# Starting credit of one on five loop semaphores (den_done, o_copied, rden_done, l_act, l_dve) and the matching wait thresholds across PE, ScalarE, VectorE and GpSimd

A Trainium2 kernel in raw Bass, reviewed for correctness before it was run.

## The reference

~~~python
import numpy as np
import jax
import jax.numpy as jnp
def _softmax(x, axis=-1):
    return jax.nn.softmax(x, axis=axis)
def _gelu(x):
    return jax.nn.gelu(x, approximate=True)
def _silu(x):
    return jax.nn.silu(x)
def _sigmoid(x):
    return jax.nn.sigmoid(x)
def _layernorm(x, axis=-1, eps=1e-5):
    m = jnp.mean(x, axis=axis, keepdims=True)
    v = jnp.var(x, axis=axis, keepdims=True)
    return (x - m) / jnp.sqrt(v + eps)
def _scatter_add(tgt, idx, src, axis=0):
    return tgt.at[idx].add(src)
def _segment_sum(src, seg, n):
    return jax.ops.segment_sum(src, seg, n)
kernel_name = 'mk_conv_preact_d2_conv_nchw384_ee4bc8'
def setup_inputs(seed: int = 0):
    np.random.seed(seed)
    _w = jnp.asarray
    def _rec_inputs():
        import jax
        import jax.numpy as jnp
        _gk = jax.random.key(seed)
        x = -0.0001538 + 1 * jax.random.normal(jax.random.fold_in(_gk, 1), (16, 384, 32, 32), jnp.float32)
        return x
    x = _rec_inputs()
    def _L0_conv_setup():
        import jax, jax.numpy as jnp
        import numpy as np
        DIM = 384
        DIM_HEAD = 32
        NUM_HEAD = DIM // DIM_HEAD
        SCALE = DIM_HEAD ** (-0.5)
        key = jax.random.key(seed)
        k1, k2, k3, k4 = jax.random.split(key, 4)
        x = jax.random.normal(k1, (16, DIM, 32, 32), dtype=jnp.float32)
        qkv_w = jax.random.normal(k2, (3 * DIM, DIM), dtype=jnp.float32) * DIM ** (-0.5)
        proj_w = jax.random.normal(k3, (DIM, DIM), dtype=jnp.float32) * DIM ** (-0.5)
        proj_b = jax.random.normal(k4, (DIM,), dtype=jnp.float32) * 0.01
        return {'x': x, 'qkv_w': qkv_w, 'proj_w': proj_w, 'proj_b': proj_b}
    _L0_conv_all = _L0_conv_setup()
    _L0_conv_in = {k: v for k, v in _L0_conv_all.items() if k in ('qkv_w', 'proj_w', 'proj_b', )}
    del _L0_conv_all
    def _L1_conv_setup():
        import jax, jax.numpy as jnp
        import numpy as np
        HEADS = 8
        HEAD_DIM = 48
        FOLD = 2
        PROP = 4
        EPS = 1e-12
        def _fold(t, f):
            b, c, Wd, Hd = t.shape
            w, h = (Wd // f, Hd // f)
            t = t.reshape(b, c, f, w, f, h).transpose(0, 2, 4, 1, 3, 5)
            return t.reshape(b * f * f, c, w, h)
        def _unfold(t, f):
            bff, c, w, h = t.shape
            b = bff // (f * f)
            t = t.reshape(b, f, f, c, w, h).transpose(0, 3, 1, 4, 2, 5)
            return t.reshape(b, c, f * w, f * h)
        def _adaptive_avg_pool(t, pw, ph):
            b, c, w, h = t.shape
            return t.reshape(b, c, pw, w // pw, ph, h // ph).mean(axis=(3, 5))
        key = jax.random.key(seed)
        ks = jax.random.split(key, 6)
        B, C, H, W = (32, 384, 56, 56)
        D = HEADS * HEAD_DIM
        return {'x': jax.random.normal(ks[0], (B, C, H, W), jnp.float32), 'Wf': jax.random.normal(ks[1], (D, C), jnp.float32) * 0.02, 'bf': jnp.zeros((D,), jnp.float32), 'Wv': jax.random.normal(ks[2], (D, C), jnp.float32) * 0.02, 'bv': jnp.zeros((D,), jnp.float32), 'Wp': jax.random.normal(ks[3], (C, D), jnp.float32) * 0.02, 'bp': jnp.zeros((C,), jnp.float32), 'sim_alpha': jnp.ones((1,), jnp.float32), 'sim_beta': jnp.zeros((1,), jnp.float32)}
    _L1_conv_all = _L1_conv_setup()
    _L1_conv_in = {k: v for k, v in _L1_conv_all.items() if k in ('Wf', 'bf', 'Wv', 'bv', 'Wp', 'bp', 'sim_alpha', 'sim_beta', )}
    del _L1_conv_all
    return {
        "x": x,
        "L0_conv_qkv_w": _L0_conv_in["qkv_w"],
        "L0_conv_proj_w": _L0_conv_in["proj_w"],
        "L0_conv_proj_b": _L0_conv_in["proj_b"],
        "L1_conv_Wf": _L1_conv_in["Wf"],
        "L1_conv_bf": _L1_conv_in["bf"],
        "L1_conv_Wv": _L1_conv_in["Wv"],
        "L1_conv_bv": _L1_conv_in["bv"],
        "L1_conv_Wp": _L1_conv_in["Wp"],
        "L1_conv_bp": _L1_conv_in["bp"],
        "L1_conv_sim_alpha": _L1_conv_in["sim_alpha"],
        "L1_conv_sim_beta": _L1_conv_in["sim_beta"],
    }
def reference(x, L0_conv_qkv_w, L0_conv_proj_w, L0_conv_proj_b, L1_conv_Wf, L1_conv_bf, L1_conv_Wv, L1_conv_bv, L1_conv_Wp, L1_conv_bp, L1_conv_sim_alpha, L1_conv_sim_beta):
    import jax
    import jax.numpy as jnp
    def _L0_conv_ref(x, qkv_w, proj_w, proj_b):
        import jax, jax.numpy as jnp
        import numpy as np
        DIM = 384
        DIM_HEAD = 32
        NUM_HEAD = DIM // DIM_HEAD
        SCALE = DIM_HEAD ** (-0.5)
        B, C, H, W = x.shape
        N = H * W
        xt = x.reshape(B, C, N).transpose(0, 2, 1)
        qkv = jnp.einsum('bnc,oc->bno', xt, qkv_w)
        qkv = qkv.reshape(B, N, 3, NUM_HEAD, DIM_HEAD).transpose(2, 0, 3, 1, 4)
        q, k, v = (qkv[0], qkv[1], qkv[2])
        attn = jnp.einsum('bhnd,bhmd->bhnm', q, k) * SCALE
        attn = jax.nn.softmax(attn, axis=-1)
        out = jnp.einsum('bhnm,bhmd->bhnd', attn, v)
        out = out.transpose(0, 2, 1, 3).reshape(B, N, C)
        out = jnp.einsum('bnc,oc->bno', out, proj_w) + proj_b
        return out.transpose(0, 2, 1).reshape(B, C, H, W)
    def _L1_conv_ref(x, Wf, bf, Wv, bv, Wp, bp, sim_alpha, sim_beta):
        import jax, jax.numpy as jnp
        import numpy as np
        HEADS = 8
        HEAD_DIM = 48
        FOLD = 2
        PROP = 4
        EPS = 1e-12
        def _fold(t, f):
            b, c, Wd, Hd = t.shape
            w, h = (Wd // f, Hd // f)
            t = t.reshape(b, c, f, w, f, h).transpose(0, 2, 4, 1, 3, 5)
            return t.reshape(b * f * f, c, w, h)
        def _unfold(t, f):
            bff, c, w, h = t.shape
            b = bff // (f * f)
            t = t.reshape(b, f, f, c, w, h).transpose(0, 3, 1, 4, 2, 5)
            return t.reshape(b, c, f * w, f * h)
        def _adaptive_avg_pool(t, pw, ph):
            b, c, w, h = t.shape
            return t.reshape(b, c, pw, w // pw, ph, h // ph).mean(axis=(3, 5))
        v = jnp.einsum('bchw,dc->bdhw', x, Wv) + bv[None, :, None, None]
        f = jnp.einsum('bchw,dc->bdhw', x, Wf) + bf[None, :, None, None]
        def split_heads(t):
            b, d, w, h = t.shape
            return t.reshape(b * HEADS, d // HEADS, w, h)
        f = _fold(split_heads(f), FOLD)
        v = _fold(split_heads(v), FOLD)
        b, c, w, h = f.shape
        centers = _adaptive_avg_pool(f, PROP, PROP)
        vc = _adaptive_avg_pool(v, PROP, PROP).reshape(b, c, -1).transpose(0, 2, 1)
        cen = centers.reshape(b, c, -1).transpose(0, 2, 1)
        tok = f.reshape(b, c, -1).transpose(0, 2, 1)
        cen_n = cen / jnp.maximum(jnp.linalg.norm(cen, axis=-1, keepdims=True), EPS)
        tok_n = tok / jnp.maximum(jnp.linalg.norm(tok, axis=-1, keepdims=True), EPS)
        sim = jax.nn.sigmoid(sim_beta + sim_alpha * jnp.einsum('bmc,bnc->bmn', cen_n, tok_n))
        idx = jnp.argmax(sim, axis=1)
        mask = jax.nn.one_hot(idx, sim.shape[1], dtype=sim.dtype).transpose(0, 2, 1)
        sim = sim * mask
        v2 = v.reshape(b, c, -1).transpose(0, 2, 1)
        agg = (jnp.einsum('bmn,bnc->bmc', sim, v2) + vc) / (sim.sum(-1, keepdims=True) + 1.0)
        out = jnp.einsum('bmn,bmc->bnc', sim, agg)
        out = out.transpose(0, 2, 1).reshape(b, c, w, h)
        out = _unfold(out, FOLD)
        be, _, W2, H2 = out.shape
        out = out.reshape(be // HEADS, HEADS * c, W2, H2)
        out = jnp.einsum('bdhw,od->bohw', out, Wp) + bp[None, :, None, None]
        return out
    def _gn(v, G=32, eps=1e-5):
        B_, C_, H_, W_ = v.shape
        g = v.reshape(B_, G, C_ // G, H_, W_)
        m = jnp.mean(g, axis=(2, 3, 4), keepdims=True)
        s = jnp.var(g, axis=(2, 3, 4), keepdims=True)
        return ((g - m) / jnp.sqrt(s + eps)).reshape(v.shape)
    def _ln_c(v, eps=1e-6):
        m = jnp.mean(v, axis=1, keepdims=True)
        s = jnp.var(v, axis=1, keepdims=True)
        return (v - m) / jnp.sqrt(s + eps)
    def _ln_t(v, eps=1e-5):
        m = jnp.mean(v, axis=-1, keepdims=True)
        s = jnp.var(v, axis=-1, keepdims=True)
        return (v - m) / jnp.sqrt(s + eps)
    def _to_tokens(v):
        B_, C_, H_, W_ = v.shape
        return v.reshape(B_, C_, H_ * W_).transpose(0, 2, 1)
    def _from_tokens(t, like):
        B_, C_, H_, W_ = like.shape
        return t.transpose(0, 2, 1).reshape(B_, C_, H_, W_)
    x = x + _L0_conv_ref(_gn(x), L0_conv_qkv_w, L0_conv_proj_w, L0_conv_proj_b)
    x = x + _L1_conv_ref(_gn(x), L1_conv_Wf, L1_conv_bf, L1_conv_Wv, L1_conv_bv, L1_conv_Wp, L1_conv_bp, L1_conv_sim_alpha, L1_conv_sim_beta)
    return x
_drawn_inputs = setup_inputs
def setup_inputs(seed=0):
    import zlib
    import numpy as np
    out = dict(_drawn_inputs(seed))
    spreads = {'L1_conv_bf': (0.0, 0.768), 'L1_conv_bv': (0.0, 0.342), 'L1_conv_bp': (0.0, 0.1)}
    factors = {'L0_conv_proj_b': 6.136, 'L1_conv_Wf': 2.702}
    for name, (base, spread) in spreads.items():
        noise = np.random.default_rng([zlib.crc32(name.encode()), seed]).standard_normal(out[name].shape)
        drawn = base * np.exp(spread * noise) if base else spread * noise
        out[name] = jnp.asarray(drawn.astype(out[name].dtype))
    for name, factor in factors.items():
        out[name] = (out[name] * factor).astype(out[name].dtype)
    return out
~~~

## The kernel before

This version passed the check below.

Parts that the change does not touch are left out, as marked.

~~~python
from contextlib import ExitStack
import concourse.bass as bass
from concourse import mybir
P = 128
C, KC = 384, 3
N = 1024
HEADS0, DH0 = 12, 32
GROUPS, HPG = 3, 4
HEADS1, DH1 = 8, 48
QUADS, QT = 4, 256
CENT = 16
HM = HEADS1 * CENT
STEPS = 16
SCALE0 = float(DH0) ** -0.5
GN_GROUPS, GN_EPS = 32, 1e-5
NORM_EPS2 = 1e-24
VW = C + 1
KROWS = 98
C_ID, C_GA, C_BD, C_MD, C_SEL, C_W16, C_ONE, C_NH = 0, 128, 224, 608, 632, 1144, 1160, 1288
C_COLS = 1289
def work_items():
    at = [[] for _ in range(GROUPS * STEPS + 1)]
# ... lines 23 to 39 left out
WORK = work_items()
WORK_N = sum(map(len, WORK))
PRE_WORK = ([("gs1", 0), ("gs2", 0)] + [("qk", c) for c in range(4)] + [("v", t) for t in range(8)]
            + [("max", m) for m in range(32)] + [("nm", 0)] + [("max", m) for m in range(32, 64)]
            + [("nm", 1)] + [("qk1", c) for c in range(4)])
PRE_N = len(PRE_WORK)
assert WORK_N % 2 == 0 and PRE_N % 2 == 0
def layer1_items():
# ... lines 48 to 54 left out
    for t in range(8):
# ... lines 56 to 58 left out
        if t == 4:
            out += [("gc", 0, 3, "D")]
        if t in (5, 6, 7):
            out += [("G", t - 5, 2 + (t - 5) % 2, "A")]
    out += [("num", 0, 0, "D"), ("num", 1, 1, "D"), ("agg", 0, 2, "D"), ("sT", 0, 6, "A")]
    for q in range(QUADS):
        out += [("aT", q, 6 + q % 2, "A")]
        if q + 2 < QUADS:
            out += [("num", q + 2, q % 2, "D")]
        out += [("MT", q, 2 + q % 2, "A")]
        if q + 1 < QUADS:
            out += [("agg", q + 1, 2 + (q + 1) % 2, "D")]
# ... lines 71 to 73 left out
    return out
L1 = layer1_items()
L1_AT = {(k, i): n for n, (k, i, _, _) in enumerate(L1)}
L1_N = len(L1)
L1_D = sum(w == "D" for _, _, _, w in L1)
L1_A = L1_N - L1_D
def freed_before(n):
    bank = L1[n][2]
    for m in range(n - 1, -1, -1):
        if L1[m][2] == bank:
            who = L1[m][3]
            return who, sum(w == who for _, _, _, w in L1[:m + 1])
    return None, 0
def act_items(kind, i):
    return sum(w == "A" for _, _, _, w in L1[:L1_AT[kind, i] + 1])
def conv_kernel(nc, samples, x, qkv_t, proj_t, proj_b, wf_t, wf_n, bf, wv_t, bv, wp_t, bp, alpha, beta, consts, y):
    f32, f32r = mybir.dt.float32, mybir.dt.float32r
    ALU, ACT, AX = mybir.AluOpType, mybir.ActivationFunctionType, mybir.AxisListType
    ctx = ExitStack()
    with ctx:
        def sb(name, shape, dt=f32):
            return ctx.enter_context(nc.sbuf_tensor(name, shape, dt))
        def sem(name):
            return ctx.enter_context(nc.semaphore(name))
# ... lines 98 to 164 left out
        bank = [ctx.enter_context(nc.psum_tensor(f"bank{i}", [P, 2 if i in (0, 2) else 1, 512], f32))
# ... lines 166 to 177 left out
        sum_done = sem("sum_done")
        den_done = sem("den_done")
        o_copied = sem("o_copied")
        rden_done = sem("rden_done")
        ao_done = sem("ao_done")
        work_ready = sem("work_ready")
# ... lines 184 to 197 left out
        l_ready = sem("l_ready")
        l_act = sem("l_act")
        l_dve = sem("l_dve")
        xn1_ready = sem("xn1_ready")
        pxn_ready = sem("pxn_ready")
# ... lines 203 to 217 left out
        PAIRS = samples // 2
        UNIT_TILES = 2 * STEPS
# ... lines 220 to 286 left out
        def _(pe):
# ... lines 288 to 300 left out
                    last = mm(out[:, 0:C], xn[:, k, t * P:t * P + P], wqkv[:, k, 2 * C:3 * C],
                              start=(k == 0), stop=(k == KC - 1))
                return last
            def group_stats(out):
                for k in range(KC):
                    last = mm(out[64:96, 0:2], grp_avg[:, k, :], mv[:, k, :], start=(k == 0), stop=(k == KC - 1))
                return last
            def group_back(out):
                for k in range(KC):
                    last = mm(out[:, 2 * k:2 * k + 2], grp_back[:, k, :], gst[64:96, 0:2], start=True, stop=True)
                return last
            def max_rows(out):
                return nc.tensor.transpose(out[0:16, 0:P], nmx[:, :], ident)
            pe.sem_inc(pv_done, 3)
            pe.wait_ge(const_in, 16 * 20)
            pe.wait_ge(const_done, 1)
            for i, (kind, a) in enumerate(PRE_WORK):
                out = work[i % 2]
                pe.wait_ge(work_free, i + 1)
                if kind == "gs1":
                    pe.wait_ge(mv_ready, 1)
                    group_stats(out).then_inc(work_ready, 1)
                elif kind == "gs2":
                    pe.wait_ge(gb_ready, 1)
                    group_back(out).then_inc(work_ready, 1)
                elif kind in ("qk", "qk1"):
                    if a == 0:
                        pe.wait_ge(xn_ready, 1)
                    qk_chunk(kind == "qk1", a, out).then_inc(work_ready, 1)
                elif kind == "v":
                    value_tile(a, out).then_inc(work_ready, 1)
                elif kind == "max":
                    if a in (0, 8, 16, 24):
                        pe.wait_ge(stack_in[a // 8], 96)
                    max_tile(a, 0, out).then_inc(work_ready, 1)
                else:
                    pe.wait_ge(negmax, a + 1)
                    max_rows(out).then_inc(work_ready, 1)
            pe.wait_ge(v0_ready, 8)
            with pe.Fori(0, PAIRS) as it:
                for j in range(2):
                    def count(per, n):
                        return it * (2 * per) + (j * per + n)
                    pe.wait_ge(l_act, count(L1_A, 0))
                    pe.wait_ge(l_dve, count(L1_D, 0))
                    done = 0
                    for S in range(GROUPS * STEPS + 4):
                        g, s = divmod(S, STEPS)
                        half, kb = divmod(s, 8)
                        u = 3 * j + g
                        items = list(WORK[S]) if S < len(WORK) else []
                        def work_item():
                            nonlocal done
                            if not items:
                                return
                            kind, a = items.pop(0)
                            i = done
                            done += 1
                            out = work[i % 2]
# ... lines 360 to 381 left out
                                    pe.wait_ge(nm_in, count(6 * 32, 32 * (2 * g + half + 1)))
                                pe.wait_ge(exp_done, count(96, t + 1))
                                for e in range(2):
                                    h = 2 * p + e
                                    last = mm(score[p][:, e, :], ks[0:KROWS, u % 2, h, kb * P:kb * P + P],
                                              qs[0:KROWS, u % 2, half, h, :],
                                              start=True, stop=True)
                                last.then_inc(score_ready, 1)
                            work_item()
                        work_item()
                        if 1 <= S <= GROUPS * STEPS:
                            T = S - 1
                            tg, tkb = T // STEPS, T % 8
                            if tkb == 0:
                                pe.wait_ge(o_copied, count(6, T // 8))
                            pe.wait_ge(exp_done, count(96, 2 * T + 4))
                            for h in range(HPG):
                                r = slice(32 * h, 32 * h + 32)
                                last = mm(obank[r, :], vt0[:, tkb, tg * P + 32 * h:tg * P + 32 * h + 32],
                                          prob[:, (2 * T + h // 2) % 6, (h % 2) * 512:(h % 2) * 512 + 512],
                                          start=(tkb == 0), stop=(tkb == 7))
                            last.then_inc(pv_done, 1)
                        while len(items) > 0:
                            work_item()
                        if S >= 4 and S % 2 == 0 and (S - 4) // 2 < 24:
                            d = (S - 4) // 2
                            if d % 4 == 0:
                                pe.wait_ge(rden_done, count(6, d // 4))
                            pe.wait_ge(sum_done, count(48, 2 * d + 6))
                            for h in range(HPG):
                                r = slice(32 * h, 32 * h + 32)
                                last = mm(dbank[r, :], ones[:, 0:32],
                                          psums[:, h // 2, (h % 2) * 512:(h % 2) * 512 + 512],
                                          start=(d % 4 == 0), stop=(d % 4 == 3))
                            last.then_inc(den_done, 1)
                    pe.wait_ge(o_copied, count(6, 6))
                    pe.wait_ge(rden_done, count(6, 6))
                    pe.wait_ge(exp_done, count(96, 98))
                    for n, (kind, a, bk, who) in enumerate(L1):
                        out = lb[bk]
                        before, freed = freed_before(n)
                        if before == "A":
                            pe.wait_ge(l_act, count(L1_A, freed))
                        elif before == "D":
                            pe.wait_ge(l_dve, count(L1_D, freed))
                        if kind == "proj":
                            oc, half = divmod(a, 2)
                            pe.wait_ge(ao_done, count(6, 6))
                            for k in range(KC):
                                last = mm(out, wproj[:, k, oc * P:oc * P + P], ao[:, k, half * 512:half * 512 + 512],
                                          start=(k == 0), stop=(k == KC - 1))
                        elif kind == "vp":
                            last = value_tile(a, out)
                        elif kind == "gs1":
                            pe.wait_ge(mv_ready, count(2, 3))
                            last = group_stats(out)
                        elif kind == "gs2":
                            pe.wait_ge(gb_ready, count(2, 3))
                            last = group_back(out)
# ... lines 441 to 455 left out
                        elif kind == "cenT":
                            pe.wait_ge(cen_ready, count(1, 1))
                            for k in range(KC):
                                last = mm(out[:, 64 * k:64 * k + 64], cen[:, k * P:k * P + P], ident[0:64, 0:64],
                                          start=True, stop=True)
                        elif kind == "gc":
                            pe.wait_ge(bd_ready, count(1, 1))
                            for k in range(KC):
                                last = mm(out[96:97, :], bf_c[:, k:k + 1], bdc[:, k, :], start=(k == 0), stop=(k == KC - 1))
                        elif kind == "G":
                            for k in range(KC):
                                last = mm(out, wfn[:, k, a * P:a * P + P], bdc[:, k, :], start=(k == 0), stop=(k == KC - 1))
                        elif kind == "num":
                            if a == 0:
                                pe.wait_ge(l_act, count(L1_A, act_items("G", 2)))
                                pe.wait_ge(l_dve, count(L1_D, sum(w == "D" for _, _, _, w in L1[:L1_AT["gc", 0] + 1])))
                            for hf in range(2):
                                o = out[:, hf * P:hf * P + P]
                                for k in range(KC):
                                    mm(o, xn1[:, k, a, hf * P:hf * P + P], gmat[:, k, a * P:a * P + P],
                                       start=(k == 0), stop=False)
                                last = mm(o, ones[96:97, :], gcr[:, a * P:a * P + P], start=False, stop=True)
                        elif kind == "agg":
                            pe.wait_ge(sim_ready, count(QUADS, a + 1))
                            for hf in range(2):
                                mm(out[:, 0:VW], simm[:, a % 2, hf * P:hf * P + P], vt1[:, 2 * a + hf, :],
                                   start=(hf == 0), stop=False)
                            last = mm(out[:, 0:VW], sel_q[:, a, :], vcx[:, :], start=False, stop=True)
                        elif kind == "sT":
                            for hf in range(2):
                                last = nc.tensor.transpose(out[:, hf * P:hf * P + P], simm[:, a % 2, hf * P:hf * P + P], ident)
                        elif kind == "aT":
                            pe.wait_ge(agg_ready, count(QUADS, a + 1))
                            for k in range(KC):
                                last = nc.tensor.transpose(out[:, k * P:k * P + P], agg[:, k * P:k * P + P], ident)
                        elif kind == "MT":
                            pe.wait_ge(l_act, count(L1_A, act_items("aT", a)))
                            for k in range(KC):
                                last = mm(out[:, 0:C], aggt[:, k, :], wp[:, k, :], start=(k == 0), stop=(k == KC - 1))
                        elif kind in ("outa", "outb"):
                            pe.wait_ge(l_act, count(L1_A, act_items("MT", a)))
                            for e, oc in enumerate((0, 1) if kind == "outa" else (2,)):
                                last = mm(out[:, e * QT:e * QT + QT], mts[:, oc * P:oc * P + P], simt, start=True, stop=True)
                        last.then_inc(l_ready, 1)
        @block.scalar
        def _(act):
            def norm0(slot):
                for k in range(KC):
                    last = nc.scalar.activation(xn[:, k, :], xs[:, slot, k, :], ACT.Identity,
                                                bias=sc0[:, k, 1:2], scale=sc0[:, k, 0:1])
                return last
            act.sem_inc(exp_done, 2)
            act.wait_ge(sc_ready, 1)
            norm0(0).then_inc(xn_ready, 1)
            for i, (kind, a) in enumerate(PRE_WORK):
                if kind in ("qk", "qk1"):
                    if kind == "qk1" and a == 0:
                        for h in range(HPG):
                            act.wait_ge(stack_in[h], 96)
                    act.wait_ge(work_ready, i + 1)
                    nc.scalar.activation(qkn[:, a // 2, 0, (a % 2) * 512:(a % 2) * 512 + 512], work[i % 2],
                                         ACT.Copy).then_inc(qk_hi, 1)
            with act.Fori(0, PAIRS) as it:
                for j in range(2):
                    def count(per, n):
                        return it * (2 * per) + (j * per + n)
                    done = 0
                    for S in range(GROUPS * STEPS + 1):
                        g, s = divmod(S, STEPS)
                        if S < GROUPS * STEPS:
                            for p in range(2):
                                t = 2 * S + p
                                act.wait_ge(score_ready, count(96, t + 1))
                                act.wait_ge(pv_done, count(48, S + 1))
                                act.wait_ge(sum_done, count(48, 2 * ((S - 3) // 2) + p + 5))
                                nc.scalar.activation(prob[:, t % 6, :], score[p][:, :, :].rearrange("p e n -> p (e n)"),
                                                     ACT.Exp, scale=SCALE0).then_inc(exp_done, 1)
                                if p == 0 and S % 8 == 1 and S > 8:
                                    H = S // 8 - 1
                                    act.wait_ge(pv_done, count(48, 3 + 8 * (H + 1)))
                                    nc.scalar.activation(ao[:, H // 2, (H % 2) * 512:(H % 2) * 512 + 512], obank,
                                                         ACT.Copy).then_inc(o_copied, 1)
                        else:
                            act.wait_ge(pv_done, count(48, 3 + 48))
                            nc.scalar.activation(ao[:, 2, 512:1024], obank, ACT.Copy).then_inc(o_copied, 1)
                        for kind, a in WORK[S]:
                            if kind == "qk":
                                if a == 0:
                                    for h in range(HPG):
                                        act.wait_ge(stack_in[h], count(3 * 96, 96 * (g + 2)))
                                act.wait_ge(work_ready, count(WORK_N, PRE_N + done + 1))
                                nc.scalar.activation(qkn[:, a // 2, 0, (a % 2) * 512:(a % 2) * 512 + 512],
                                                     work[done % 2], ACT.Copy).then_inc(qk_hi, 1)
# ... lines 549 to 551 left out
                        if S == 17:
                            act.wait_ge(sc_ready, count(2, 2))
                            act.wait_ge(work_ready, count(WORK_N, PRE_N + qk_end + 1))
                            norm0(1 - j).then_inc(xn_ready, 1)
                    def item(kind, a):
                        n = L1_AT[kind, a]
                        act.wait_ge(l_ready, count(L1_N, n + 1))
                        return lb[L1[n][2]]
                    def value_copy(a):
                        nc.scalar.activation(vt0[:, a, :], item("vp", a)[:, 0:C], ACT.Copy).then_inc(l_act, 1)
                    for a in range(5):
                        value_copy(a)
                    act.wait_ge(sc_ready, count(2, 3))
                    for k in range(KC):
                        for f1 in range(2):
# ... lines 567 to 570 left out
                    for a in range(5, 8):
                        value_copy(a)
                    nc.scalar.activation(vcx[:, 0:C], item("vc", 0)[0:64, 0:C], ACT.Copy).then_inc(l_act, 1)
                    for t in range(8):
                        out = item("f", t)
                        act.wait_ge(sq_used, count(8, t + 1))
                        nc.scalar.activation(sq[:, t % 2, :], out[:, 0:C], ACT.Square).then_inc(l_act, 1)
                        if t in (5, 6, 7):
                            nc.scalar.activation(gmat[:, t - 5, :], item("G", t - 5), ACT.Copy).then_inc(l_act, 1)
                    def sim_exp(q):
                        act.wait_ge(cos_ready, count(QUADS, q + 1))
                        nc.scalar.activation(cosb, cosb, ACT.Exp, bias=nbeta, scale=nalpha).then_inc(sexp_ready, 1)
                    def sim_t(q):
                        nc.scalar.activation(simt, item("sT", q)[:, 0:QT], ACT.Copy).then_inc(l_act, 1)
                    sim_exp(0)
                    sim_exp(1)
                    sim_t(0)
                    for q in range(QUADS):
                        nc.scalar.activation(aggt.rearrange("p k n -> p (k n)"), item("aT", q)[:, 0:C], ACT.Copy).then_inc(l_act, 1)
                        if q + 2 < QUADS:
                            sim_exp(q + 2)
                        nc.scalar.activation(mts, item("MT", q)[:, 0:C], ACT.Copy).then_inc(l_act, 1)
                        if q + 1 < QUADS:
                            sim_t(q + 1)
        @block.vector
        def _(dve):
# ... lines 597 to 611 left out
            G = slice(64, 96)
# ... lines 613 to 618 left out
                                       op0=ALU.mult, op1=ALU.mult).then_inc(gb_ready, 1)
            def max_item(m, out):
                i = m // 2 % 16
                v.tensor_reduce(mx[:, m // 32, i, m % 2:m % 2 + 1], out, AX.X, ALU.max).then_inc(work_free, 1)
            def negated_maxima(half):
                v.tensor_reduce(nmx[:, :], mx[:, half, :, :], AX.X, ALU.max, negate=True).then_inc(negmax, 1)
            def maxima_parts(out):
                link(v.tensor_copy(nmp[:, 0, :], out[0:16, 0:P]))
                v.tensor_tensor(nmp[:, 1, :], out[0:16, 0:P], nmp[:, 0, :].bitcast(f32), ALU.subtract).then_inc(nm_ready, 1)
            def low_part(a, out):
                r = slice((a % 2) * 512, (a % 2) * 512 + 512)
                v.tensor_tensor(qkn[:, a // 2, 1, r], out, qkn[:, a // 2, 0, r].bitcast(f32), ALU.subtract).then_inc(qk_lo, 1)
            dve.sem_inc(work_free, 2)
            dve.sem_inc(sq_used, 2)
            for b in range(2):
                v.memset(ks[96:98, b, :, :].bitcast(f32), 1.0)
            dve.wait_ge(const_in, 16 * 20)
            link(v.tensor_scalar(cols[:, 9:11], cols[:, 9:11], -1.0, None, ALU.mult))
            v.tensor_tensor(bvm[:, :], bvm[:, :], mask_hm, ALU.mult).then_inc(const_done, 1)
            dve.wait_ge(x_in, 16 * KC)
            for k in range(KC):
                for half in range(2):
                    last = v.bn_stats(st6[:, k, half, :], xs[:, 0, k, half * 512:half * 512 + 512])
            link(last)
            channel_moments()
            for i, (kind, a) in enumerate(PRE_WORK):
                out = work[i % 2]
                if kind == "max":
                    dve.wait_ge(work_ready, i + 1)
# ... lines 648 to 651 left out
                elif kind == "nm":
# ... lines 653 to 655 left out
                    dve.wait_ge(nm_ready, a + 1)
                    dve.sem_inc(work_free, 1)
                elif kind in ("qk", "qk1"):
                    dve.wait_ge(qk_hi, (4 if kind == "qk1" else 0) + a + 1)
                    low_part(a, out)
                    dve.wait_ge(qk_lo, (4 if kind == "qk1" else 0) + a + 1)
                    dve.sem_inc(work_free, 1)
                elif kind == "v":
                    dve.wait_ge(work_ready, i + 1)
                    link(v.tensor_copy(vt0[:, a, :], out[:, 0:C]))
                    dve.sem_inc(work_free, 1)
                    dve.sem_inc(v0_ready, 1)
                elif kind == "gs1":
                    dve.wait_ge(work_ready, i + 1)
                    link(v.tensor_copy(gst[G, 2:4], out[G, 0:2]))
                    dve.sem_inc(work_free, 1)
                    group_variance()
                    dve.wait_ge(rstd_ready, 1)
                    group_shift()
                else:
                    dve.wait_ge(work_ready, i + 1)
                    link(v.tensor_copy(sc0[:, :, :].rearrange("p k n -> p (k n)"), out[:, 0:6]))
                    dve.sem_inc(work_free, 1)
                    dve.sem_inc(sc_ready, 1)
            pre_links = linked[0]
            with dve.Fori(0, PAIRS) as it:
                base[0] = it * CHAIN_PAIR
                for j in range(2):
                    def count(per, n):
                        return it * (2 * per) + (j * per + n)
                    done = 0
                    def released(ins):
                        ins.then_inc(work_free, 1)
                        dve.wait_ge(work_free, count(WORK_N, PRE_N + 2 + done + 1))
                    def normalise_half(H):
                        dve.wait_ge(den_done, count(24, 4 * H + 4))
                        v.reciprocal(rden[:, :], dbank).then_inc(rden_done, 1)
                        dve.wait_ge(rden_done, count(6, H + 1))
                        dve.wait_ge(o_copied, count(6, H + 1))
                        o = ao[:, H // 2, (H % 2) * 512:(H % 2) * 512 + 512]
                        v.tensor_tensor(o, o, rden[:, :], ALU.mult).then_inc(ao_done, 1)
                    for S in range(GROUPS * STEPS + 1):
                        g = S // STEPS
                        if S == 0:
                            dve.wait_ge(x_in, count(16 * KC, 32 * KC))
                        if S < 6:
                            last = v.bn_stats(st6[:, S // 2, S % 2, :], xs[:, 1 - j, S // 2, (S % 2) * 512:(S % 2) * 512 + 512])
                            if S == 5:
                                link(last)
                        if S == 11:
                            dve.wait_ge(rstd_ready, count(2, 2))
                            group_shift()
                        for kind, a in WORK[S]:
# ... lines 709 to 716 left out
                            elif kind == "nm":
# ... lines 718 to 720 left out
                                dve.wait_ge(nm_ready, count(6, n))
                                dve.sem_inc(work_free, 1)
                            elif kind == "qk":
                                dve.wait_ge(qk_hi, count(12, 8 + 4 * g + a + 1))
                                low_part(a, out)
                                dve.wait_ge(qk_lo, count(12, 8 + 4 * g + a + 1))
                                dve.sem_inc(work_free, 1)
                            elif kind == "gs1":
                                released(v.tensor_copy(gst[G, 2:4], out[G, 0:2]))
                                group_variance()
                            else:
                                released(v.tensor_copy(sc0[:, :, :].rearrange("p k n -> p (k n)"), out[:, 0:6]))
                                dve.sem_inc(sc_ready, 1)
                            done += 1
                        if S == 5:
                            channel_moments()
                        if S % 8 == 2 and S > 8:
                            normalise_half(S // 8 - 1)
                    normalise_half(5)
                    freed = [0]
                    def item(kind, a=0):
                        n = L1_AT[kind, a]
                        assert sum(w == "D" for _, _, _, w in L1[:n]) == freed[0], (kind, a)
                        dve.wait_ge(l_ready, count(L1_N, n + 1))
                        return lb[L1[n][2]]
                    def read(ins, then=False):
                        freed[0] += 1
                        ins.then_inc(l_dve, 1)
                        if then:
                            dve.wait_ge(l_dve, count(L1_D, freed[0]))
                    for i in range(6):
                        oc, half = divmod(i, 2)
                        o = xs[:, j, oc, half * 512:half * 512 + 512]
                        read(v.scalar_tensor_tensor(out=o, in0=item("proj", i), scalar=pb_c[:, oc:oc + 1], in1=o,
                                                    op0=ALU.add, op1=ALU.add), then=True)
                        last = v.bn_stats(st6[:, oc, half, :], o)
                    link(last)
                    for k in range(KC):
                        last = v.tensor_reduce(pool1[:, k, :], xs[:, j, k, :].rearrange("p (n i) -> p n i", i=4), AX.X, ALU.add)
                    link(last)
                    for k in range(KC):
                        for f1 in range(2):
                            src = pool1[:, k, 128 * f1:128 * f1 + 128].rearrange("p (w i f h) -> p f w h i", w=4, i=4, f=2)
                            dst = pxn[:, k, 32 * f1:32 * f1 + 32].rearrange("p (f w h) -> p f w h", f=2, w=4)
# ... lines 765 to 772 left out
                    read(v.tensor_copy(sc1[:, :, :].rearrange("p k n -> p (k n)"), item("gs2")[:, 0:6]), then=True)
                    dve.sem_inc(sc_ready, 1)
                    for k in range(KC):
                        last = v.tensor_scalar(pxn[:, k, :], pxn[:, k, :], sc1[:, k, 0:1], sc1[:, k, 1:2], ALU.mult, ALU.add)
                    last.then_inc(pxn_ready, 1)
                    v.memset(vt1[:, :, C:VW], 1.0)
                    v.memset(vcx[:, C:VW], 1.0)
                    read(v.tensor_tensor(cen, item("cen")[0:64, 0:C], bfb[:, :], ALU.add), then=True)
                    link(v.tensor_tensor(csq, cen, cen, ALU.mult))
                    link(v.tensor_reduce(cn2[:, 0, :], csq.rearrange("p (h d) -> p h d", h=HEADS1), AX.X, ALU.add))
                    v.tensor_scalar(cn2[:, 0, :], cn2[:, 0, :], NORM_EPS2, None, ALU.max).then_inc(cnorm_ready, 1)
                    def tile_values(t):
                        read(v.tensor_copy(vt1[:, t, 0:C], item("v", t)[:, 0:C]))
                    def tile_norms(t):
                        dve.wait_ge(l_act, count(L1_A, act_items("f", t)))
                        v.tensor_reduce(nsq[:, t, :], sq[:, t % 2, :].rearrange("p (h d) -> p h d", h=HEADS1),
                                        AX.X, ALU.add).then_inc(sq_used, 1)
                    tile_values(0)
                    dve.wait_ge(crn_ready, count(1, 1))
                    v.tensor_tensor(cen.rearrange("p (h d) -> p h d", h=HEADS1), cen.rearrange("p (h d) -> p h d", h=HEADS1),
                                    cn2[:, 1, :].unsqueeze(2).to_broadcast((64, HEADS1, DH1)), ALU.mult).then_inc(cen_ready, 1)
                    tile_norms(0)
                    for t in range(1, 8):
                        tile_values(t)
                        tile_norms(t)
                        if t == 2:
                            out = item("cenT")
                            for k in range(KC):
                                ins = v.tensor_tensor(
# ... lines 802 to 805 left out
                            read(ins, then=True)
                            dve.sem_inc(bd_ready, 1)
                        if t == 4:
                            read(v.tensor_copy(gcr, item("gc")[96:97, :]))
                    dve.wait_ge(sq_used, count(8, 2 + 8))
                    v.tensor_scalar(nsq[:, :, :], nsq[:, :, :], NORM_EPS2, None, ALU.max).then_inc(norm_ready, 1)
# ... lines 812 to 815 left out
                    def cosines(q):
                        if q == 0:
                            dve.wait_ge(rn_ready, count(1, 1))
                        read(v.tensor_tensor(hmview(cosb), hmview(item("num", q)[:, 0:QT]),
                                             over_centres(rn[:, 2 * q:2 * q + 2, :].rearrange("p t h -> p (t h)")), ALU.mult), then=True)
                        dve.sem_inc(cos_ready, 1)
                    def sigmoids(q):
                        dve.wait_ge(sexp_ready, count(QUADS, q + 1))
                        link(v.tensor_scalar(cosb, cosb, 1.0, None, ALU.add))
                        link(v.reciprocal(sig, cosb))
                    def only_first_largest(q):
# ... lines 827 to 832 left out
                        if q >= 2:
                            dve.wait_ge(l_ready, count(L1_N, L1_AT["sT", q - 2] + 1))
                        v.tensor_tensor(simm[:, q % 2, :], eq, sig, ALU.mult).then_inc(sim_ready, 1)
                    def aggregates(q):
# ... lines 837 to 841 left out
                    def outputs(q):
                        for kind, ocs in (("outa", (0, 1)), ("outb", (2,))):
# ... lines 844 to 848 left out
                            read(ins, then=(kind == "outb"))
                        dve.sem_inc(y_ready, 1)
                    cosines(0)
                    sigmoids(0)
# ... lines 853 to 863 left out
                assert linked[0] == pre_links + CHAIN_PAIR, (linked[0], pre_links)
        @block.gpsimd
        def _(pool):
            pool.sem_inc(sum_done, 4)
            pool.wait_ge(const_in, 16 * 20)
            pool.wait_ge(var_ready, 1)
            nc.gpsimd.tensor_tensor(gst[64:96, 0:1], gst[64:96, 4:5], neg_half[64:96, :], ALU.pow).then_inc(rstd_ready, 1)
            with pool.Fori(0, PAIRS) as it:
                for j in range(2):
                    def count(per, n):
                        return it * (2 * per) + (j * per + n)
                    for d in range(24):
                        for p in range(2):
                            pool.wait_ge(exp_done, count(96, 2 + 4 * d + 2 + p + 1))
                            pool.wait_ge(den_done, count(24, d))
                            nc.gpsimd.tensor_tensor(psums[:, p, :], prob[:, (4 * d + p) % 6, :],
                                                    prob[:, (4 * d + 2 + p) % 6, :], ALU.add).then_inc(sum_done, 1)
                        if d == 4:
                            pool.wait_ge(var_ready, count(2, 2))
                            pool.wait_ge(sum_done, count(48, 2 * d + 6))
                            nc.gpsimd.tensor_tensor(gst[64:96, 0:1], gst[64:96, 4:5], neg_half[64:96, :],
                                                    ALU.pow).then_inc(rstd_ready, 1)
                            pool.wait_ge(rstd_ready, count(2, 2))
                    pool.wait_ge(var_ready, count(2, 3))
                    pool.wait_ge(sum_done, count(48, 52))
                    nc.gpsimd.tensor_tensor(gst[64:96, 0:1], gst[64:96, 4:5], neg_half[64:96, :],
                                            ALU.pow).then_inc(rstd_ready, 1)
                    pool.wait_ge(rstd_ready, count(2, 3))
                    pool.wait_ge(cnorm_ready, count(1, 1))
                    nc.gpsimd.tensor_tensor(cn2[:, 1, :], cn2[:, 0, :], neg_half[0:64, :].to_broadcast((64, HEADS1)),
                                            ALU.pow).then_inc(crn_ready, 1)
                    pool.wait_ge(norm_ready, count(1, 1))
                    nc.gpsimd.tensor_tensor(rn[:, :, :].rearrange("p t h -> p (t h)"), nsq[:, :, :].rearrange("p t h -> p (t h)"),
                                            neg_half.to_broadcast((P, 64)), ALU.pow).then_inc(rn_ready, 1)
CHAIN_PAIR = 100
SAMPLES = 16
# ... lines 900 to 919 left out
def kernel(x, L0_conv_qkv_w, L0_conv_proj_w, L0_conv_proj_b, L1_conv_Wf, L1_conv_bf, L1_conv_Wv, L1_conv_bv,
# ... lines 921 to 937 left out
    args = [nc.dram_tensor(n, v.shape, mybir.dt.float32, kind="ExternalInput").ap() for n, v in arrays.items()]
    y = nc.dram_tensor("y", (samples, C, N), mybir.dt.float32, kind="ExternalOutput").ap()
# ... lines 940 to 943 left out
~~~

## The change

The change gives five semaphores that pace the per-sample loop an initial count of one, issued by the engine that later produces that semaphore's increments. Every wait on those semaphores is raised by one to match. The first trip then waits for at least 1 instead of 0, as already holds for `pv_done`, `exp_done`, `sum_done` and `work_free`. The schedule and the arithmetic are meant to stay the same.

~~~diff
--- before.py
+++ after.py
@@ -311,8 +311,9 @@
                 return last
             def max_rows(out):
                 return nc.tensor.transpose(out[0:16, 0:P], nmx[:, :], ident)
             pe.sem_inc(pv_done, 3)
+            pe.sem_inc(den_done, 1)
             pe.wait_ge(const_in, 16 * 20)
             pe.wait_ge(const_done, 1)
             for i, (kind, a) in enumerate(PRE_WORK):
                 out = work[i % 2]
@@ -340,10 +341,10 @@
             with pe.Fori(0, PAIRS) as it:
                 for j in range(2):
                     def count(per, n):
                         return it * (2 * per) + (j * per + n)
-                    pe.wait_ge(l_act, count(L1_A, 0))
-                    pe.wait_ge(l_dve, count(L1_D, 0))
+                    pe.wait_ge(l_act, count(L1_A, 1 + 0))
+                    pe.wait_ge(l_dve, count(L1_D, 1 + 0))
                     done = 0
                     for S in range(GROUPS * STEPS + 4):
                         g, s = divmod(S, STEPS)
                         half, kb = divmod(s, 8)
@@ -392,9 +393,9 @@
                         if 1 <= S <= GROUPS * STEPS:
                             T = S - 1
                             tg, tkb = T // STEPS, T % 8
                             if tkb == 0:
-                                pe.wait_ge(o_copied, count(6, T // 8))
+                                pe.wait_ge(o_copied, count(6, 1 + T // 8))
                             pe.wait_ge(exp_done, count(96, 2 * T + 4))
                             for h in range(HPG):
                                 r = slice(32 * h, 32 * h + 32)
                                 last = mm(obank[r, :], vt0[:, tkb, tg * P + 32 * h:tg * P + 32 * h + 32],
@@ -405,26 +406,26 @@
                             work_item()
                         if S >= 4 and S % 2 == 0 and (S - 4) // 2 < 24:
                             d = (S - 4) // 2
                             if d % 4 == 0:
-                                pe.wait_ge(rden_done, count(6, d // 4))
+                                pe.wait_ge(rden_done, count(6, 1 + d // 4))
                             pe.wait_ge(sum_done, count(48, 2 * d + 6))
                             for h in range(HPG):
                                 r = slice(32 * h, 32 * h + 32)
                                 last = mm(dbank[r, :], ones[:, 0:32],
                                           psums[:, h // 2, (h % 2) * 512:(h % 2) * 512 + 512],
                                           start=(d % 4 == 0), stop=(d % 4 == 3))
                             last.then_inc(den_done, 1)
-                    pe.wait_ge(o_copied, count(6, 6))
-                    pe.wait_ge(rden_done, count(6, 6))
+                    pe.wait_ge(o_copied, count(6, 1 + 6))
+                    pe.wait_ge(rden_done, count(6, 1 + 6))
                     pe.wait_ge(exp_done, count(96, 98))
                     for n, (kind, a, bk, who) in enumerate(L1):
                         out = lb[bk]
                         before, freed = freed_before(n)
                         if before == "A":
-                            pe.wait_ge(l_act, count(L1_A, freed))
+                            pe.wait_ge(l_act, count(L1_A, 1 + freed))
                         elif before == "D":
-                            pe.wait_ge(l_dve, count(L1_D, freed))
+                            pe.wait_ge(l_dve, count(L1_D, 1 + freed))
                         if kind == "proj":
                             oc, half = divmod(a, 2)
                             pe.wait_ge(ao_done, count(6, 6))
                             for k in range(KC):
@@ -466,10 +467,10 @@
                             for k in range(KC):
                                 last = mm(out, wfn[:, k, a * P:a * P + P], bdc[:, k, :], start=(k == 0), stop=(k == KC - 1))
                         elif kind == "num":
                             if a == 0:
-                                pe.wait_ge(l_act, count(L1_A, act_items("G", 2)))
-                                pe.wait_ge(l_dve, count(L1_D, sum(w == "D" for _, _, _, w in L1[:L1_AT["gc", 0] + 1])))
+                                pe.wait_ge(l_act, count(L1_A, 1 + act_items("G", 2)))
+                                pe.wait_ge(l_dve, count(L1_D, 1 + sum(w == "D" for _, _, _, w in L1[:L1_AT["gc", 0] + 1])))
                             for hf in range(2):
                                 o = out[:, hf * P:hf * P + P]
                                 for k in range(KC):
                                     mm(o, xn1[:, k, a, hf * P:hf * P + P], gmat[:, k, a * P:a * P + P],
@@ -488,13 +489,13 @@
                             pe.wait_ge(agg_ready, count(QUADS, a + 1))
                             for k in range(KC):
                                 last = nc.tensor.transpose(out[:, k * P:k * P + P], agg[:, k * P:k * P + P], ident)
                         elif kind == "MT":
-                            pe.wait_ge(l_act, count(L1_A, act_items("aT", a)))
+                            pe.wait_ge(l_act, count(L1_A, 1 + act_items("aT", a)))
                             for k in range(KC):
                                 last = mm(out[:, 0:C], aggt[:, k, :], wp[:, k, :], start=(k == 0), stop=(k == KC - 1))
                         elif kind in ("outa", "outb"):
-                            pe.wait_ge(l_act, count(L1_A, act_items("MT", a)))
+                            pe.wait_ge(l_act, count(L1_A, 1 + act_items("MT", a)))
                             for e, oc in enumerate((0, 1) if kind == "outa" else (2,)):
                                 last = mm(out[:, e * QT:e * QT + QT], mts[:, oc * P:oc * P + P], simt, start=True, stop=True)
                         last.then_inc(l_ready, 1)
         @block.scalar
@@ -504,8 +505,10 @@
                     last = nc.scalar.activation(xn[:, k, :], xs[:, slot, k, :], ACT.Identity,
                                                 bias=sc0[:, k, 1:2], scale=sc0[:, k, 0:1])
                 return last
             act.sem_inc(exp_done, 2)
+            act.sem_inc(o_copied, 1)
+            act.sem_inc(l_act, 1)
             act.wait_ge(sc_ready, 1)
             norm0(0).then_inc(xn_ready, 1)
             for i, (kind, a) in enumerate(PRE_WORK):
                 if kind in ("qk", "qk1"):
@@ -629,8 +632,10 @@
                 r = slice((a % 2) * 512, (a % 2) * 512 + 512)
                 v.tensor_tensor(qkn[:, a // 2, 1, r], out, qkn[:, a // 2, 0, r].bitcast(f32), ALU.subtract).then_inc(qk_lo, 1)
             dve.sem_inc(work_free, 2)
             dve.sem_inc(sq_used, 2)
+            dve.sem_inc(rden_done, 1)
+            dve.sem_inc(l_dve, 1)
             for b in range(2):
                 v.memset(ks[96:98, b, :, :].bitcast(f32), 1.0)
             dve.wait_ge(const_in, 16 * 20)
             link(v.tensor_scalar(cols[:, 9:11], cols[:, 9:11], -1.0, None, ALU.mult))
@@ -687,12 +692,12 @@
                     def released(ins):
                         ins.then_inc(work_free, 1)
                         dve.wait_ge(work_free, count(WORK_N, PRE_N + 2 + done + 1))
                     def normalise_half(H):
-                        dve.wait_ge(den_done, count(24, 4 * H + 4))
+                        dve.wait_ge(den_done, count(24, 1 + 4 * H + 4))
                         v.reciprocal(rden[:, :], dbank).then_inc(rden_done, 1)
-                        dve.wait_ge(rden_done, count(6, H + 1))
-                        dve.wait_ge(o_copied, count(6, H + 1))
+                        dve.wait_ge(rden_done, count(6, 1 + H + 1))
+                        dve.wait_ge(o_copied, count(6, 1 + H + 1))
                         o = ao[:, H // 2, (H % 2) * 512:(H % 2) * 512 + 512]
                         v.tensor_tensor(o, o, rden[:, :], ALU.mult).then_inc(ao_done, 1)
                     for S in range(GROUPS * STEPS + 1):
                         g = S // STEPS
@@ -746,9 +751,9 @@
                     def read(ins, then=False):
                         freed[0] += 1
                         ins.then_inc(l_dve, 1)
                         if then:
-                            dve.wait_ge(l_dve, count(L1_D, freed[0]))
+                            dve.wait_ge(l_dve, count(L1_D, 1 + freed[0]))
                     for i in range(6):
                         oc, half = divmod(i, 2)
                         o = xs[:, j, oc, half * 512:half * 512 + 512]
                         read(v.scalar_tensor_tensor(out=o, in0=item("proj", i), scalar=pb_c[:, oc:oc + 1], in1=o,
@@ -783,9 +788,9 @@
                     v.tensor_scalar(cn2[:, 0, :], cn2[:, 0, :], NORM_EPS2, None, ALU.max).then_inc(cnorm_ready, 1)
                     def tile_values(t):
                         read(v.tensor_copy(vt1[:, t, 0:C], item("v", t)[:, 0:C]))
                     def tile_norms(t):
-                        dve.wait_ge(l_act, count(L1_A, act_items("f", t)))
+                        dve.wait_ge(l_act, count(L1_A, 1 + act_items("f", t)))
                         v.tensor_reduce(nsq[:, t, :], sq[:, t % 2, :].rearrange("p (h d) -> p h d", h=HEADS1),
                                         AX.X, ALU.add).then_inc(sq_used, 1)
                     tile_values(0)
                     dve.wait_ge(crn_ready, count(1, 1))
@@ -874,9 +879,9 @@
                         return it * (2 * per) + (j * per + n)
                     for d in range(24):
                         for p in range(2):
                             pool.wait_ge(exp_done, count(96, 2 + 4 * d + 2 + p + 1))
-                            pool.wait_ge(den_done, count(24, d))
+                            pool.wait_ge(den_done, count(24, 1 + d))
                             nc.gpsimd.tensor_tensor(psums[:, p, :], prob[:, (4 * d + p) % 6, :],
                                                     prob[:, (4 * d + 2 + p) % 6, :], ALU.add).then_inc(sum_done, 1)
                         if d == 4:
                             pool.wait_ge(var_ready, count(2, 2))
~~~

## The check

The check is the build for the chip, then a run in the instruction-level simulator with its race detector on. The run must end, and the outputs must be finite and agree with the reference within bounds. The ways it can end:

A. it passes
B. a data race: two accesses to the same memory (SBUF, PSUM or DRAM) that nothing orders, a PSUM bank conflict among them
C. a semaphore race: a wait that different increments can meet, or an increment or clear that is not ordered with a wait and can change what the wait sees
D. deadlock or hang: instructions wait on each other for ever, whether the build finds the cycle, the simulator stops, or the run times out
E. NaN or inf turns up in an output or on the way
F. wrong values: finite, but they differ from the reference by more than the check allows
G. a read of memory that was never written or still holds another tile's data, or an access out of bounds
H. the build refuses the kernel: no space, an operand or instruction that the hardware rules do not allow, or a check of the builder such as low-precision accumulation
I. the chip stops the program with an error

## The review, before the run

The change moves no data access. What can break is one semaphore whose credit and wait offsets disagree. A missed offset on a wait loosens it by one and gives a race where no other wait covers the access. An offset on a semaphore without a credit makes the last wait unreachable and hangs.

**den_done.** The credit is `pe.sem_inc(den_done, 1)`, and the only other increments are PE's `last.then_inc(den_done, 1)`, 24 per sample.
- GpSimd waits `count(24, 1 + d)` before overwriting `psums`. That is the credit plus the d matmul groups that must have read it.
- VectorE waits `count(24, 1 + 4 * H + 4)` before reading `dbank`.
- In the last sample (it=7, j=1, H=5) the threshold is 336+24+25 = 385. The total supply is 1+16·24 = 385, so it is reached exactly.
- At the sample boundary, d=0 with j=1 needs 25, which is the credit plus all 24 groups of sample 0.

**rden_done.** The credit and the reciprocals are both on VectorE, six per sample.
- PE's `count(6, 1 + d // 4)` guards the restart of `dbank`.
- `count(6, 1 + 6)` guards its reuse in the layer-1 phase.
- VectorE's own `count(6, 1 + H + 1)` guards the read of `rden`.
- The last threshold is 84+6+7 = 97, against a supply of 1+96 = 97.

**o_copied.** The credit and both copy sites are on ScalarE.
- PE waits `1 + T // 8` before the `start=True` matmul into `obank`. At T=8 that is 2, the credit plus copy 0, which is the right one.
- VectorE waits `1 + H + 1` before multiplying `ao` in place.
- The conditional copy site gives H=0..4, and the `else` branch gives the sixth, so the supply is again 97.

**l_act.** The credit is on ScalarE, as are its producers. All visible waits are shifted: the top of the sample (`1 + 0`), `1 + freed`, `act_items("G", 2)`, `act_items("aT", a)`, `act_items("MT", a)`, and VectorE's `tile_norms`. The helper `act_items` still returns the unbiased count and the offset is added once at each call, so nothing is doubled.

**l_dve.** The credit and producers are on VectorE. Shifted waits are the top of the sample, `1 + freed`, the `gc` condition in `num`, and `read(..., then=True)`. The Python list `freed[0]` remains unbiased, so the assert in `item` still compares like with like.

**Neighbours left alone.** `sum_done`, `exp_done`, `pv_done`, `ao_done`, `l_ready`, `sc_ready`, `sq_used` and `work_free` receive no new credit, and their thresholds are unchanged. `count(6, 6)` on `ao_done` correctly stays at 6.

**Order of credit and wait.** Each `sem_inc` precedes every wait in its engine's visible stream, so no engine can block before giving its credit. PE's first use of `l_act` and `l_dve`, and GpSimd's first use of `den_done`, cannot form a cycle.

**Semaphore races.** Each of the five still has a single incrementing engine, and its credit comes first in that engine's program. This is the form already accepted for `pe.sem_inc(pv_done, 3)` and `dve.sem_inc(sq_used, 2)`. No threshold can be met by a different mix of increments than before.

**PSUM and SBUF reuse.** Each shifted wait names the same producing instruction as before. The order on `obank`, `dbank`, `psums`, the `lb` banks, `gmat`, `aggt`, `mts` and `sq` is therefore unchanged.

**Build.** The thresholds keep the form `it * const + const`. The credits do not go through `link`, so the `CHAIN_PAIR` assert is unaffected. Final counts grow by one.

**Numerics, shapes, dtypes and uninitialised reads.** None of these is touched.

**Least trusted place.** This is the code that is not shown, such as the DMA queues and the middle of the layer-1 VectorE code. An unshifted wait on `l_act` or `l_dve` there would let a reader through one event early. The visible edits, down to the literal `1 + 0`, look like a uniform replacement over all waits on these five names. Every visible wait on them is covered.

Chances: A 93%, B 3%, C 1%, D 1.5%, E 0.2%, F 0.5%, G 0.3%, H 0.4%, I 0.1%.

Forecast: A

## The result

The version passed the check.

## Which parts matter

Each of these was run through the same check:

- the change without its part at lines 424 to 471 (from `pe.wait_ge(l_act, count(L1_A, freed))`) of the kernel before: failed with a data race ("PsumBankConflict: PSUM bank conflict (core 0): DVE READ(bank0) and the earlier PE WRITE(bank0) both use PSUM bank 0, partitions 0-31, and nothing orders them: the earlier instruction is PE instruction #853 and engine DVE is only synchronized with PE instructions through #843. Two engines may not access one 2048-byte PSUM bank within the same 32-partition quadrant at the same time, reads included and whether or not their bytes overlap (here partitions 0-127 on PE and 0-127 on DVE): the bank is one single-ported RAM per partition and the hardware does not ")
- the change without its part at lines 633 to 694 (from `for b in range(2):`) of the kernel before: deadlocked ("DeadlockException: Deadlock detected! / simulate(): machine quiescent with 6 timeline(s) still parked — deadlock: /   core 0 I-11204: parked on SemWait { wait: SyncWait { sync_type: semaphore, id: 131, ant_name: Some("l_dve"), wait_mode: sem_ge_reg, wait_value: None, wait_reg: Some("PE_tmp_686") }, receive_overhead_ns: 12 }")

## Why

The version holds because each of the five semaphores got one credit, and every wait on it that is printed rose by exactly one. Each wait therefore still names the same producing instruction as before. Two runs with a part left out test two ways this can go wrong.

**Bank reuse in the layer-1 phase (`l_act`, `l_dve`).** PE may overwrite a bank of `lb` only after the previous item's reader is done. The guards are `pe.wait_ge(l_act, count(L1_A, 1 + freed))` and its `l_dve` twin. `freed_before` counts the reader's events up to and including the one that frees the bank.

- One run kept the credits but left both of these lines, and the two `num` waits, without the offset. The credit then stood in for one real read.
- It failed with a PSUM bank conflict: "engine DVE is only synchronized with PE instructions through #843", while PE #853 had already written `bank0`.
- A DVE reader fits the `before == "D"` line, where PE writes a later item before DVE has read the earlier one. The run removed four lines together, so it does not separate them.

**Credits on VectorE (`rden_done`, `l_dve`).** The other run dropped `dve.sem_inc(rden_done, 1)` and `dve.sem_inc(l_dve, 1)`, together with the offsets in `normalise_half`. It deadlocked with a waiter on `l_dve` whose register is `PE_tmp_686`.

- In code order, PE meets `pe.wait_ge(l_dve, count(L1_D, 1 + 0))` at the top of the loop body. At it=0, j=0 the threshold is 1.
- In the printed code VectorE's `l_dve` increments come only from `read(...)`, after `normalise_half(5)`.
- That call waits on `den_done`, which PE raises beyond its credit only after the wait where it is parked. So PE waits on VectorE and VectorE waits on PE.

The tool text names one parked timeline of six. That it is this wait is derived from the code.

**`den_done`.** GpSimd's `pool.wait_ge(den_done, count(24, 1 + d))` orders the overwrite of `psums` behind PE's d earlier groups. The last VectorE threshold is 336+24+25 = 385, and the supply is 1+16·24 = 385.

- Without the credit, GpSimd at d=0 would wait for 1. PE's first group waits for `sum_done` 6, of which only 4 is credit, so neither could proceed (not run).
- With the offset missing in `normalise_half`, VectorE could read `dbank` after three of four groups. The second run removed that offset too, but stopped before it could show.

**`o_copied` and `rden_done`.** Both reach 1+96 = 97, and the last waits ask for 84+6+7 = 97. PE's `count(6, 1 + T // 8)` keeps the restart of `obank` behind the copy of the previous half. A missing `o_copied` credit would stop PE at T=0, since the first copy needs `pv_done` at 11 (not run).

**Not settled.** No run isolates any one of the five semaphores, or any single line. That no unshifted wait on these names in the parts left out does harm rests on the pass alone.

## On a chip

On a chip a loosened wait of this kind need not stop the run: the Trainium skill's PSUM page says a bank collision raises an error status while the run still completes, with colliding reads mostly returning wrong data. That page also says an increment on a sequencer instruction does not signal that earlier engine work has completed; by the code the five credits announce no data, so that does not touch them. Nothing shown covers a chip run of this kernel.

## The review in hindsight

The forecast was right. The deciding step was pairing every visible wait with its credit and closing the totals: 385 against 385 for `den_done`, and 97 against 97 for `rden_done` and `o_copied`. Checking that each `sem_inc` precedes every wait in its engine's visible stream then ruled out a startup cycle.

Its opening claim, "A missed offset on a wait loosens it by one and gives a race", fits the first left-out run, where four offsets were missing at once.

One statement was right but incomplete. "An offset on a semaphore without a credit makes the last wait unreachable and hangs" names the last wait alone. In the second left-out run, by the code, the cycle already closes at the first `l_dve` wait in PE's loop body, where the threshold is 1 and VectorE's first `l_dve` increment lies downstream of PE.

For `l_act` and `l_dve` the review gave no totals, only a list of waits. A symbolic check was available: at the top of the last sample the threshold is 15·L1_D+1, which is the credit plus 15 full samples.

## What to carry to other kernels

When a semaphore gets a starting credit, list every wait on it on every engine and check that each moves by the same amount as the credit. A wait left behind counts the credit as a real event and can let a writer into a bank before its reader, as the first left-out run showed. When waits move but the credit is missing, look at the first trip: if the producer's first increment depends on the waiter, the program stops there, as the second run showed. Compare the largest threshold with the total supply as a final check.
